# A change to a kernel

A Trainium2 kernel in raw Bass. Each change is traced through the code before it is run; then its result is given, and at the end why.

## The inputs

From the reference program:

~~~python
kernel_name = 'mk_decoder_preln_d1_seqx_r4_0ad0e3'
~~~

The reference program's inputs, by name, type and shape:

~~~text
x: float32 [8, 512, 256]
ctx_512: float32 [8, 512, 128]
L0_attn_W_qkv: float32 [768, 256]
L0_attn_b_qkv: float32 [768]
L0_attn_W_out: float32 [256, 256]
L0_attn_b_out: float32 [256]
L0_xattn_Wk: float32 [256, 256]
L0_xattn_bk: float32 [256]
L0_xattn_Wq: float32 [256, 256]
L0_xattn_bq: float32 [256]
L0_xattn_Wv: float32 [256, 256]
L0_xattn_bv: float32 [256]
L0_xattn_Wck: float32 [128, 256]
L0_xattn_bck: float32 [256]
L0_xattn_Wcq: float32 [256, 256]
L0_xattn_bcq: float32 [256]
L0_xattn_Wcv: float32 [128, 256]
L0_xattn_bcv: float32 [256]
L0_xattn_Wp: float32 [256, 256]
L0_xattn_bp: float32 [256]
L0_ffn_Wg: float32 [256, 16]
L0_ffn_w1: float32 [16, 256, 1024]
L0_ffn_w2: float32 [16, 1024, 256]
~~~

## The kernel

This version passes the check below. Parts that the changes do not touch are left out, as marked.

~~~python
from contextlib import ExitStack
import numpy as np
import concourse.bass as bass
from concourse import mybir
F32 = mybir.dt.float32
F16 = mybir.dt.float16
BF16 = mybir.dt.bfloat16
U32 = mybir.dt.uint32
ALU = mybir.AluOpType
ACT = mybir.ActivationFunctionType
AX_X = mybir.AxisListType.X
P = 128
NB, T, D, DC = 8, 512, 256, 128
H, HD = 16, 16
TT = T // P
FT = D // P
GH = 4
NG = H // GH
SLOTS = NG * TT * 2
S_UNITS = H * TT
RING_S = RING_K = 3
LEAD = 12
E, CAP, F = 16, NB * T // 16, 1024
FF = F // P
PART = 64
STACK = 3 * HD
MROWS = STACK + 2
PAIRS = H // 2
S_BANKS = ((1, 2), (0, 1), (2, 0)) * 10 + ((1, 2), (1, 0))
WSCALE = 16.0
MSCALE = 1024.0
SM_SCALE = HD ** -0.5
P_RING = 4
PACKED = 16 * 2 * FT
NO_ROW = 65536
NEG = -1e30
LN_EPS = 1e-5
def q_from(kind, kt):
    return kt * P if kind == "B" else 0
class Body:
    def __init__(self, kind, prev, nxt, nx2, n, dn=0, route=False):
        self.kind, self.prev, self.nxt, self.nx2, self.route = kind, prev, nxt, nx2, route
        self.parity = n % 2
        self.fin = prev if prev in ("A", "C") else None
        self.attn_slot = 16 if kind else 7
        self.ln_slot, self.norm_slot = (5, 9) if nx2 == "B" else (2, 6)
        self.load_slots = (6, 7, 8, 9, 11, 12, 15, 16) if kind else (2, 2, 3, 3, 4, 4, 5, 5)
        self.n, self.dn = n, dn
        self.base, self.stride, self.i = {}, {}, 0
    def at(self, sem, k=0):
        return self.base[sem] + self.i * self.stride.get(sem, 0) + k if self.stride.get(sem, 0) \
            else self.base[sem] + k
    def batch(self, ahead=0):
        n = self.n + ahead
        if n < NB:
            return n + self.dn * self.i if self.dn else n
        b = (n - NB) // 2
        return b + (self.dn // 2) * self.i if self.dn else b
# ... lines 59 to 100 left out
    def av(self, t):
        kind = self.kind if t >= 3 else self.prev
        if not kind:
            return None
        half = (t + 1) % 2
        unit = (t - 3 - half) % SLOTS
        first = q_from(kind, unit % 8 // 2)
        q0, q1 = max(first, half * T // 2), (half + 1) * T // 2
        return (t < 3, unit, q0, q1, q0 == first) if q0 < q1 else None
    def av_count(self, t):
        return sum(self.av(i) is not None for i in range(t + 1))
    def jobs(self):
        out = []
        if self.nxt:
            out += [(2, "v", 0), (4, "v", 1), (29, "negmax", 0)]
        if self.kind:
            out += [(5, "negmax", 1), (13, "negmax", 2), (21, "negmax", 3)]
        if self.nx2 == "A":
            out += [(6, "xT", 0), (7 if self.n < 0 else 8, "xT", 1)]
            out += [({-2: 9, -1: 17}[self.n] + 2 * j if self.n < 0 else 10 + 4 * j, "proj", j) for j in range(4)]
        if self.nx2 == "B":
            out += [(9, "xT", 0), (11, "xT", 1), (14, "proj", 0), (16, "proj", 1), (18, "proj", 2), (22, "proj", 3)]
        if self.nx2 == "C":
            out += [(7, "ctxT", 0), (9, "proj", 0), (11, "proj", 1), (14, "proj", 2), (17, "proj", 3)]
        if self.fin:
            out += [(23 + (self.nx2 == "B"), "out", 0), (27, "out", 1)] if self.kind else [(8, "out", 0), (9, "out", 1)]
        if self.route:
            out += [(19, "zT", 0), (20, "zT", 1), (22, "logits", 0), (25, "count", 0)]
        return sorted(out, key=lambda j: j[0])
    def freed(self, idx):
        if idx < 0:
            return ("rope_in" if self.n < 0 else "negmax_rows" if self.kind else "route_dve"), 0
        _, name, j = self.jobs()[idx]
        if name == "proj":
            return ("rope_in" if self.nx2 == "A" else "lo_out"), j + 1
        if name == "negmax":
            return "negmax_rows", (j if j else 4) if self.kind else 1
        return {"xT": ("xT_lo", j + 1), "ctxT": ("ctxT_lo", 1), "zT": ("zT_out", j + 1), "v": ("v_out", 2 * j + 2),
                "out": ("x_out", j + 1), "logits": ("route_dve", 2),
                "count": ("route_dve", 12)}[name]
ROUTE_STEPS = 18
LOADS = [(qk, hh, rows, kept) for qk, halves in ((0, ((0, 0, 1), (1, 0, 2))), (1, ((0, 0, 2), (2, 1, 1))))
# ... lines 143 to 170 left out
def stretches(eng, blocks):
    for times, bodies in blocks:
        if times == 1:
            for b in bodies:
                yield b
        else:
            with eng.Fori(0, times) as i:
                for b in bodies:
                    b.i = i
                    yield b
                    b.i = 0
def need(eng, sem, value):
    if not isinstance(value, int) or value > 0:
        eng.wait_ge(sem, value)
def build(nc, a):
    blocks, total = plan()
    ctx = ExitStack()
    with ctx:
        def sb(name, shape, dt):
            return ctx.enter_context(nc.sbuf_tensor(name, shape, dt))
        def sem(name):
            return ctx.enter_context(nc.semaphore(name))
        parts_dram = nc.dram_tensor("parts_scratch", [2, 2, 2, 2, HD, PAIRS * T], F16).ap()
        recip_dram = nc.dram_tensor("recip_scratch", [H, T], F32).ap()
        rows_dram = nc.dram_tensor("rows_scratch", [E * CAP, D], F32).ap()
        back_dram = nc.dram_tensor("back_scratch", [E * CAP, D + 2], F32).ap()
        psS = ctx.enter_context(nc.psum_tensor("psS", [P, RING_S, T], F32))
        psK = ctx.enter_context(nc.psum_tensor("psK", [P, RING_K, T], F32))
        psO = ctx.enter_context(nc.psum_tensor("psO", [P, T], F32))
        psM = ctx.enter_context(nc.psum_tensor("psM", [P, T], F32))
        X = sb("X", [P, NB, TT * D], F32)
# ... lines 202 to 204 left out
        V = sb("V", [P, 2, TT, H * 2 * HD], F32)
        parts = sb("parts", [P, 2, FT, 2, T], F16)
        xn = sb("xn", [P, TT, D], F32)
        xT = sb("xT", [P, 2, FT, T], F16)
        U = sb("U", [P, 2, T], F32)
# ... lines 210 to 227 left out
        ctxT = shared[:, 1536:2048].bitcast(F16).rearrange("p (a t) -> p a t", a=2)
        zT = shared[:, 2048:3072].rearrange("p (f t) -> p f t", f=FT)
        back = shared[:, 3072:3072 + TT * (D + 2)].rearrange("p (t d) -> p t d", t=TT)
# ... lines 231 to 252 left out
        scatter_to = sb("scatter_to", [P, TT], U32)
# ... lines 254 to 264 left out
        zeros = spare[:, 0:2048]
# ... lines 266 to 283 left out
        x0_in, x1_in, x_in, w_in, wqkv_in, bias_in, cst_in, w_hi, w_lo = (
            sem(n) for n in ("x0_in", "x1_in", "x_in", "w_in", "wqkv_in", "bias_in", "cst_in", "w_hi", "w_lo"))
        rows_zero, spare_set, stack_set, cst_set, v_ones, misc_set = (
            sem(n) for n in ("rows_zero", "spare_set", "stack_set", "cst_set", "v_ones", "misc_set"))
# ... lines 288 to 293 left out
        def s_unit(b, t, j):
            u = 2 * (t + LEAD) + j
            later = u >= S_UNITS
            return later, u % S_UNITS, 2 * t + j if b.kind else 2 * t + j - 2 * (SLOTS - LEAD)
        def pair_of(u):
            return u // 8, u % 8 // 2
        def has_s(b, later):
            return b.nxt if later else b.kind
        products = ((0, 0), (0, 1), (1, 0))
        def product(out, left, right, ks):
            steps = [(k, x, y) for k in ks for x, y in products]
            for k, x, y in steps:
                mm = nc.tensor.matmul(out, left(x, k), right(y, k), start=(k, x, y) == steps[0], stop=(k, x, y) == steps[-1])
            return mm
        def stack_of(parity, q_or_k):
            return stack[:, parity, q_or_k, :].rearrange("p (h t) -> p h t", h=PAIRS)
        def v_of(parity):
            return V[:, parity, :, :].rearrange("p k (h c) -> p k h c", h=H)
        def evacuated(b, t):
            if t == 2 and b.prev:
                return NG - 1
            return t // 8 - 1 if b.kind and t > 2 and t % 8 == 2 else None
        def expert_hi(act, e, c, loaded, which):
            src, dst, came, used, out = ((w1_sb[c], w1_parts[c], ew1_in[c], (hid_done, e * 4 - 4), w1_hi),
                                         (w2_sb[c], w2_parts[c], ew2_in[c], (y_done, e - 1), w2_hi))[which]
            act.wait_ge(came, loaded)
            need(act, *used)
            for k in range(2):
                n = src.shape[1] // 2
                o = nc.scalar.mul(dst[:, 0, n * k:n * (k + 1), :], src[:, n * k:n * (k + 1), :], WSCALE)
            o.then_inc(out, 1)
        block = ctx.enter_context(nc.Block())
        @block.sync
        def _(sp):
# ... lines 328 to 336 left out
            def load_rest():
                for n in range(2, NB):
                    sp.dma_start(X[:, n, :].rearrange("p (t d) -> p t d", t=TT),
                                 a["x"][n].rearrange("(t p) d -> p t d", p=P)).then_inc(x_in, 16)
            def load_weights():
                sp.dma_start(raw_o, a["W_out_T"].rearrange("(k p) n -> p k n", p=P)).then_inc(w_in, 16)
                for j, name in enumerate(("L0_xattn_Wq", "L0_xattn_Wk", "L0_xattn_Wv", "L0_xattn_Wcq")):
                    sp.dma_start(raw_x[:, j, :, :], a[name].rearrange("(k p) n -> p k n", p=P)).then_inc(w_in, 16)
                sp.dma_start(raw_c[:, 0, :], a["L0_xattn_Wck"]).then_inc(w_in, 16)
                sp.dma_start(raw_c[:, 1, :], a["L0_xattn_Wcv"]).then_inc(w_in, 16)
                sp.dma_start(raw_p, a["L0_xattn_Wp"].rearrange("(k p) n -> p k n", p=P)).then_inc(w_in, 16)
                sp.dma_start(wg[:, :, :], a["L0_ffn_Wg"].rearrange("(k p) n -> p k n", p=P)).then_inc(w_in, 16)
            rows_flat, back_flat = (d.rearrange("(p r) d -> p (r d)", p=P) for d in (rows_dram, back_dram))
            def clear(k):
                dst = rows_flat if k < 4 else back_flat
                n = 2048 if k < 8 else 64
                sp.dma_start(dst[:, 2048 * (k % 4 if k < 8 else 4):][:, 0:n], zeros[:, 0:n]).then_inc(rows_zero, 16)
            for b in stretches(sp, blocks):
                np_ = 1 - b.parity
                jobs = b.jobs()
                for t in range(SLOTS):
# ... lines 358 to 365 left out
                        for par in range(2):
                            for hh in range(2):
                                sp.dma_start(stack[PART * hh + STACK:PART * hh + MROWS, par, 1, :], mconst).then_inc(stack_set, 16)
                    if 1 <= b.n <= 5 and t in (19, 27) and 2 * b.n + t // 27 < 11:
                        sp.wait_ge(s["av_done"], b.at("av_done", b.av_count(t)))
                        clear(2 * b.n + t // 27 - 2)
                    if b.route and t == 14:
                        need(sp, s["x_out"], b.at("x_out", 2 if b.fin else 0))
                        gb = b.batch(-1) if b.kind is None else b.batch(-2)
                        sp.dma_start(a["out"][bass.ds(gb, 1)].rearrange("o (t p) d -> p (o t) d", p=P),
                                     X[:, bass.ds(gb, 1), :].rearrange("p o (t d) -> p (o t) d", t=TT)).then_inc(s["x_stored"], 16)
                    if t == 0 and b.nx2 == "C":
                        need(sp, s["ctxT_out"], b.at("ctxT_out"))
# ... lines 379 to 382 left out
                    for slot, name, g in jobs:
                        if name == "negmax" and t == slot:
                            sp.wait_ge(s["negmax_rows"], b.at("negmax_rows", g if b.kind and g else (4 if b.kind else 1)))
                            for part in range(2):
                                sp.dma_start(stack_of(b.parity if g else np_, 0)[STACK + part::PART, 2 * g:2 * g + 2, :],
                                             mrows[:, part, :]).then_inc(s[f"negmax_in_{g % 2}"], 16)
                    g = evacuated(b, t if t == 2 else t - 4)
                    if g is not None and t != 6:
# ... lines 391 to 408 left out
                    if b.nxt and t in b.load_slots:
                        sp.wait_ge(s["parts_stored"], b.at("parts_stored"))
                        if b.kind:
                            sp.wait_ge(s["av_done"], b.at("av_done", b.av_count(t)))
                        for i in [i for i, slot in enumerate(b.load_slots) if slot == t]:
                            qk, hh, at, (kept, n) = LOADS[i]
# ... lines 415 to 430 left out
                                sp.dma_start(parts_dram[b.parity, qk, ft, 1 - half if qk else half].rearrange("d (h t) -> h d t", h=PAIRS),
                                             parts[:, qk, ft, half, :]).then_inc(s["parts_stored"], 16)
                    if b.n == 23 and t == 16:
                        sp.wait_ge(rows_zero, 16 * 9)
                        for c in range(2):
                            sp.dma_start(w1_sb[c], a["L0_ffn_w1"][c].rearrange("(k p) f -> p k f", p=P)).then_inc(ew1_in[c], 16)
                            sp.dma_start(w2_sb[c], a["L0_ffn_w2"][c].rearrange("(k p) m -> p k m", p=P)).then_inc(ew2_in[c], 16)
            sp.wait_ge(s["scattered"], total["scattered"])
            def load_rows(e, c):
                sp.dma_start(rows_sb[c], rows_dram[bass.ds(e * CAP, CAP), :].rearrange("(s p) m -> p s m", p=P)
                             ).then_inc(rows_in[c], 16)
# ... lines 442 to 457 left out
        def _(pe):
            pe.wait_ge(cst_in, 16)
            pe.wait_ge(wqkv_in, 16 * 8)
            for b in stretches(pe, blocks):
# ... lines 462 to 468 left out
                for t in range(SLOTS):
# ... lines 470 to 485 left out
                    def maxima():
                        later, u, k = s_unit(b, t, 0)
                        kind = has_s(b, later)
                        if not kind:
                            return
                        par = np_ if later else b.parity
                        hp, qt = pair_of(u)
                        if later and u == 0:
                            if b.n in (-1, 0):
                                pe.wait_ge(stack_set, 16 * 4)
                            pe.wait_ge(s["stack_in"], b.at("stack_in", 16 * len(LOADS)))
                        need(pe, s["max_done"], b.at("max_done", k - 1))
                        n = (qt + 1) * P if kind == "B" else T
                        banks = S_BANKS[u // 2]
                        for hh in range(2):
                            rows = slice(PART * hh, PART * hh + STACK)
                            mm = nc.tensor.matmul(psS[:, banks[hh], 0:n], stack_of(par, 0)[rows, hp, qt * P:(qt + 1) * P],
                                                  stack_of(par, 1)[rows, hp, 0:n], start=True, stop=kind != "B",
                                                  skip_group_check=kind == "B")
                            if kind != "B":
                                mm.then_inc(s["scores_q"], 1)
                        if kind == "B":
                            for hh in range(2):
                                rows = slice(PART * hh, PART * (hh + 1))
                                nc.tensor.matmul(psS[:, banks[hh], n - P:n], unit_a[rows, :], mask_q[rows, :], start=False,
                                                 stop=False, skip_group_check=True)
                            for hh in range(2):
                                rows = slice(PART * hh, PART * (hh + 1))
                                mm = nc.tensor.matmul(psS[:, banks[hh], n - PART:n], unit_b[rows, :], mask_q[rows, 0:PART],
                                                      start=False, stop=True, skip_group_check=True)
                                mm.then_inc(s["scores_q"], 1)
                    def exponents():
                        if not b.kind:
                            return
                        g, kt, w = t // 8, t % 8 // 2, 2 * t
                        if t % 8 == 0:
                            pe.wait_ge(s[f"negmax_in_{g % 2}"], b.at(f"negmax_in_{g % 2}", (0, 32, 32, 64)[g]))
                        need(pe, s["exp_done"], b.at("exp_done", w - 1))
                        q0 = q_from(b.kind, kt)
                        hp = 2 * g + t % 2
                        banks = S_BANKS[t]
                        for hh in range(2):
                            rows = slice(PART * hh, PART * hh + MROWS)
                            mm = nc.tensor.matmul(psK[:, banks[hh], q0:T], stack_of(b.parity, 1)[rows, hp, kt * P:(kt + 1) * P],
                                                  stack_of(b.parity, 0)[rows, hp, q0:T],
                                                  start=True, stop=b.kind != "B", skip_group_check=b.kind == "B")
                            if b.kind != "B":
                                mm.then_inc(s["scores_k"], 1)
                        if b.kind == "B":
                            for hh in range(2):
                                rows = slice(PART * hh, PART * (hh + 1))
                                nc.tensor.matmul(psK[:, banks[hh], q0:q0 + PART], unit_a[rows, :], mask_k[rows, PART:P], start=False,
                                                 stop=False, skip_group_check=True)
                            for hh in range(2):
                                rows = slice(PART * hh, PART * (hh + 1))
                                mm = nc.tensor.matmul(psK[:, banks[hh], q0:q0 + P], unit_b[rows, :], mask_k[rows, :], start=False,
                                                      stop=True, skip_group_check=True)
                                mm.then_inc(s["scores_k"], 1)
                    maxima()
                    exponents()
                    for idx, (slot, name, j) in enumerate(jobs):
                        if slot != t:
                            continue
                        freed = b.freed(idx - 1)
                        need(pe, s[freed[0]], b.at(*freed))
                        if name == "xT" or name == "zT":
                            route = name == "zT"
                            ln_no = int(b.nx2 in ("A", "B")) + 1 if route else 1
# ... lines 554 to 559 left out
                                mm = nc.tensor.transpose(psM[:, tt * P:(tt + 1) * P], ctx_sb[:, tt, :], ident)
                        elif name == "proj":
                            ft, qk = j // 2, j % 2
                            if j == 0 and b.nx2 != "C":
                                pe.wait_ge(s["xT_lo"], b.at("xT_lo", 2))
                                if b.n < 0:
                                    pe.wait_ge(w_lo, 1)
# ... lines 567 to 570 left out
                            else:
                                def w(x, k):
                                    if b.nx2 == "A":
                                        return wqkv[:, x, k, qk * D + ft * P:qk * D + (ft + 1) * P]
                                    return wx[:, 3 if b.nx2 == "C" else qk, x, k, ft * P:(ft + 1) * P]
                                mm = product(psM[:, :], w, lambda y, k: xT[:, y, k, :], range(FT))
                        elif name == "v":
                            for i in range(2):
                                tt = 2 * j + i
                                out = psM[:, i * D:(i + 1) * D]
                                if b.nxt == "C":
# ... lines 582 to 587 left out
                        elif name == "negmax":
                            k = j if b.kind and j else (4 if b.kind else 1)
                            g = j if b.kind else 0
                            pe.wait_ge(s["max_done"], b.at("max_done", 2 * (8 * ((j or 4) - 1) + 4) if b.kind else 16))
                            mm = nc.tensor.transpose(psM[0:TT * GH, 0:P], negmax[:, g % 2, :], ident)
                        elif name == "out":
                            pe.wait_ge(s["attn_out"], b.at("attn_out", 1))
                            w = wo1 if b.fin == "A" else wp
                            for i in range(2):
                                tt = 2 * j + i
                                mm = product(psM[:, i * D:(i + 1) * D], lambda x, k: attn[:, x, k, tt * P:(tt + 1) * P],
                                             lambda y, k: w[:, y, k, :], range(FT))
                        elif name == "logits":
                            pe.wait_ge(s["zT_out"], b.at("zT_out", 2))
                            pe.wait_ge(w_in, 16 * 9)
                            for tt in range(TT):
                                for k in range(FT):
                                    mm = nc.tensor.matmul(psM[:, tt * E:(tt + 1) * E], zT[:, k, tt * P:(tt + 1) * P],
                                                          wg[:, k, :], start=k == 0, stop=k == FT - 1)
# ... lines 607 to 610 left out
                                    w = tri if o == tt else ones_bf[:, :]
                                    mm = nc.tensor.matmul(psM[:, tt * E:(tt + 1) * E], w, onehot[:, o * E:(o + 1) * E],
                                                          start=o == 0, stop=o == min(tt, TT - 1))
                        mm.then_inc(s["jobs_done"], 1)
            pe.wait_ge(s["route_dve"], total["route_dve"])
            pe.wait_ge(s["av_out"], total["av_out"])
            def transpose_rows(c, loaded, free):
                pe.wait_ge(rows_in[c], loaded)
                need(pe, rows_lo, free)
                for m in range(FT):
                    for st in range(2):
                        mm = nc.tensor.transpose(psR[c][:, m * CAP + st * P:m * CAP + (st + 1) * P],
                                                 rows_sb[c][:, st, m * P:(m + 1) * P], ident)
                mm.then_inc(rowsT_done, 1)
            def hidden(e, c):
                pe.wait_ge(w1_lo, e + 1)
                pe.wait_ge(rows_lo, e + 1)
                for f2 in range(FF // 2):
                    need(pe, hid_lo, e * 4 + f2 - 3)
                    for i in range(2):
                        f = 2 * f2 + i
                        mm = product(psH[f2][:, i * CAP:(i + 1) * CAP], lambda x, k: w1_parts[c][:, x, k, f * P:(f + 1) * P],
                                     lambda y, k: rowsT[c][:, y, k, :], range(FT))
                    mm.then_inc(hid_done, 1)
            def output(e, c, free):
                pe.wait_ge(w2_lo, e + 1)
                pe.wait_ge(hid_lo, e * 4 + 4)
                need(pe, y_out, free)
                for st in range(2):
                    mm = product(psY[c][:, st * D:(st + 1) * D], lambda x, f: hT[c][:, x, f, st * P:(st + 1) * P],
                                 lambda y, f: w2_parts[c][:, y, f, :], range(FF))
                mm.then_inc(y_done, 1)
# ... lines 643 to 748 left out
            def rows_high(e, c):
                act.wait_ge(rowsT_done, e + 1)
                need(act, hid_done, e * 4 - 4)
                nc.scalar.copy(rowsT[c][:, 0, :, :], psR[c].rearrange("p (m s) -> p m s", m=FT)).then_inc(rows_hi, 1)
            def relu_high(e, c, f2):
                act.wait_ge(hid_done, e * 4 + f2 + 1)
                if f2 == 0:
                    need(act, y_done, e - 1)
                nc.scalar.activation(hT[c][:, 0, 2 * f2:2 * f2 + 2, :], psH[f2].rearrange("p (f s) -> p f s", f=2), ACT.Relu
                                     ).then_inc(hid_hi, 1)
            def step(e, c, loaded, ahead=True):
                relu_high(e, c, 0)
                if ahead:
                    expert_hi(act, e + 1, 1 - c, loaded, 0)
                for f2 in range(1, 4):
                    relu_high(e, c, f2)
                if ahead:
                    rows_high(e + 1, 1 - c)
                    expert_hi(act, e + 1, 1 - c, loaded, 1)
# ... lines 768 to 778 left out
        def _(dve):
# ... lines 780 to 782 left out
            def expert_lo(e, c, which):
                src, dst, hi, out = ((w1_sb[c], w1_parts[c], w1_hi, w1_lo), (w2_sb[c], w2_parts[c], w2_hi, w2_lo))[which]
                dve.wait_ge(hi, e + 1)
                nc.vector.scalar_tensor_tensor(out=dst[:, 1, :, :], in0=src, scalar=WSCALE, in1=dst[:, 0, :, :],
                                               op0=ALU.mult, op1=ALU.subtract).then_inc(out, 1)
            def split_low(high, low, k):
                dve.wait_ge(w_hi, k)
                nc.vector.scalar_tensor_tensor(out=low[0], in0=low[1], scalar=WSCALE, in1=high[0],
                                               op0=ALU.mult, op1=ALU.subtract).then_inc(w_lo, 1)
# ... lines 792 to 820 left out
            for b in stretches(dve, blocks):
# ... lines 822 to 824 left out
                for t in range(SLOTS):
# ... lines 826 to 889 left out
                    for idx, (slot, name, j) in enumerate(jobs):
# ... lines 891 to 922 left out
                        elif name == "out":
                            dve.wait_ge(s["jobs_done"], done)
                            need(dve, s["x_bias"], b.at("x_bias", 0))
                            xs = X[:, bass.ds(b.batch(-1), 1), 2 * j * D:2 * (j + 1) * D].rearrange("p o d -> p (o d)")
                            nc.vector.scalar_tensor_tensor(out=xs, in0=psM[:, :], scalar=1.0 / WSCALE, in1=xs,
                                                           op0=ALU.mult, op1=ALU.add).then_inc(s["x_out"], 1)
                    if b.route:
                        layernorm(b, b.batch(-1) if b.kind is None else b.batch(-2), t, 12, ln + 1)
                        def chain(ins, k):
                            ins.then_inc(s["route_dve"], 1)
                            dve.wait_ge(s["route_dve"], b.at("route_dve", k))
                        def wide(j):
                            return rt[:, j, :].rearrange("p (t e) -> p t e", e=E)
                        def over(j):
                            return rs[:, j, :, None].to_broadcast([P, TT, E])
                        gb = b.batch(-1) if b.kind is None else b.batch(-2)
                        idx = [i for i, job in enumerate(jobs) if job[1] == "logits"][0]
                        if t == 22:
                            dve.wait_ge(s["jobs_done"], b.at("jobs_done", idx + 1))
                            logits = psM[:, 0:TT * E].rearrange("p (t e) -> p t e", e=E)
                            chain(nc.vector.tensor_reduce(rs[:, 0, :], logits, AX_X, ALU.max), 1)
                            chain(nc.vector.tensor_tensor(wide(0), logits, over(0), ALU.subtract), 2)
                        if t == 23:
                            dve.wait_ge(s["route_exp"], b.at("route_exp", 1))
                            chain(nc.vector.tensor_reduce(rs[:, 1, :], wide(1), AX_X, ALU.add), 3)
                            chain(nc.vector.reciprocal(rs[:, 2, :], rs[:, 1, :]), 4)
# ... lines 949 to 953 left out
                            chain(nc.vector.tensor_reduce(rs[:, 4, :], wide(4), AX_X, ALU.min), 9)
                            chain(nc.vector.tensor_tensor(wide(5), wide(4), over(4), ALU.is_equal), 10)
                            nc.vector.tensor_copy(onehot[:, :], rt[:, 5, :]).then_inc(s["onehot_out"], 1)
                        if t == 25:
                            dve.wait_ge(s["jobs_done"], b.at("jobs_done", idx + 2))
                            before = psM[:, 0:TT * E].rearrange("p (t e) -> p t e", e=E)
                            chain(nc.vector.tensor_tensor(wide(0), before, filled[:, None, :].to_broadcast([P, TT, E]), ALU.add), 11)
                            chain(nc.vector.tensor_tensor(filled[:, :], psM[:, TT * E:(TT + 1) * E], filled[:, :], ALU.add), 12)
# ... lines 962 to 974 left out
            def rows_low(e, c):
                dve.wait_ge(rows_hi, e + 1)
                nc.vector.tensor_tensor(rowsT[c][:, 1, :, :], psR[c].rearrange("p (m s) -> p m s", m=FT), rowsT[c][:, 0, :, :],
                                        ALU.subtract).then_inc(rows_lo, 1)
            def relu_low(e, c, split=False):
                for f2 in range(FF // 2):
                    if split and f2 == 1:
                        expert_lo(e + 1, 1 - c, 0)
                    dve.wait_ge(hid_hi, e * 4 + f2 + 1)
                    nc.vector.scalar_tensor_tensor(out=hT[c][:, 1, 2 * f2:2 * f2 + 2, :], in0=psH[f2].rearrange("p (f s) -> p f s", f=2),
                                                   scalar=0.0, in1=hT[c][:, 0, 2 * f2:2 * f2 + 2, :],
                                                   op0=ALU.max, op1=ALU.subtract).then_inc(hid_lo, 1)
            def result(e, c, loaded, put):
                dve.wait_ge(back_in[c], loaded)
                dve.wait_ge(y_done, e + 1)
                need(dve, put_done[c], put)
                nc.vector.tensor_scalar(put_to[:, c, :], back_sb[c][:, :, D + 1], -1.0, float(NO_ROW), ALU.mult, ALU.add)
                for st in range(2):
                    o = nc.vector.scalar_tensor_tensor(out=eo_sb[c][:, st, :], in0=psY[c][:, st * D:(st + 1) * D],
                                                       scalar=back_sb[c][:, st, D:D + 1], in1=back_sb[c][:, st, 0:D],
                                                       op0=ALU.mult, op1=ALU.add)
                o.then_inc(y_out, 1)
            def step(e, c, loaded, put):
                relu_low(e, c, split=True)
                rows_low(e + 1, 1 - c)
                result(e - 1, 1 - c, loaded, put)
                expert_lo(e + 1, 1 - c, 1)
# ... lines 1002 to 1013 left out
        def _(pool):
# ... lines 1015 to 1019 left out
            def rstd_of(b, k):
                need(pool, s["ln_var"], b.at("ln_var", k))
                nc.gpsimd.tensor_tensor(rstd[:, :], lnt[:, 6, :], minus_half[:, :], ALU.pow).then_inc(s["ln_rstd"], 1)
            for b in stretches(pool, blocks):
                jobs = b.jobs()
                ln = int(b.nx2 in ("A", "B"))
                for t in range(SLOTS):
# ... lines 1027 to 1039 left out
                        nc.gpsimd.tensor_tensor(attn_b if b.prev == "B" else recipB[:, :, :], packed[:, :, :],
                                                recipB[:, :, :], ALU.mult).then_inc(s["attn_mul"], 1)
# ... lines 1042 to 1049 left out
                    for slot, name, j in jobs:
                        if name == "proj" and b.nx2 == "A":
                            if t == slot + 1:
                                pool.wait_ge(s["rope_in"], b.at("rope_in", j + 1))
                                if j > 1 or b.n < 0:
                                    need(pool, s["rope_out"], b.at("rope_out", j - 1))
                                nc.gpsimd.tensor_tensor(rope_c[:, j % 2, :], rope_x[:, j % 2, :], rope_cs[:, 0, :], ALU.mult
                                                        ).then_inc(s["rope_cos"], 1)
                                pool.wait_ge(s["rope_cos"], b.at("rope_cos", j + 1))
                                pool.wait_ge(s[f"swap_in_{j % 2}"], b.at(f"swap_in_{j % 2}", 32 * (j // 2 + 1)))
                                nc.gpsimd.tensor_tensor(rope_s[:, j % 2, :], rope_s[:, j % 2, :], rope_cs[:, 1, :], ALU.mult
                                                        ).then_inc(s["rope_sin"], 1)
                                pool.wait_ge(s["rope_sin"], b.at("rope_sin", j + 1))
                                nc.gpsimd.tensor_tensor(rope_s[:, j % 2, :], rope_s[:, j % 2, :], rope_c[:, j % 2, :], ALU.add
                                                        ).then_inc(s["rope_out"], 1)
                            if t == slot + (5 if b.n < 0 else 7):
                                pool.wait_ge(s["hi_out"], b.at("hi_out", j + 1))
                                nc.gpsimd.tensor_tensor(parts[:, j % 2, j // 2, 1, :], rope_s[:, j % 2, :], parts[:, j % 2, j // 2, 0, :],
                                                        ALU.subtract).then_inc(s["lo_out"], 1)
# ... lines 1069 to 1073 left out
                        gb = b.batch(-1) if b.kind is None else b.batch(-2)
                        nc.gpsimd.tensor_copy(back[:, :, 0:D], X[:, bass.ds(gb, 1), :].rearrange("p o (t d) -> p (o t) d", t=TT)
                                              ).then_inc(s["back_set"], 1)
                    if b.route and t == 28:
                        pool.wait_ge(s["index_out"], b.at("index_out", 1))
                        nc.gpsimd.tensor_tensor(back[:, :, D], rs[:, 3, :], gate_scale[:, :], ALU.mult).then_inc(s["gate_set"], 1)
                        pool.wait_ge(rows_zero, 16 * 9)
                        pool.wait_ge(s["gate_set"], b.at("gate_set", 1))
                        for tt in range(TT):
                            nc.gpsimd.indirect_dma_start(
                                out=rows_dram[:, :], out_offset=bass.IndirectOffsetOnAxis(ap=scatter_to[:, tt:tt + 1], axis=0),
                                in_=xn[:, tt, :], in_offset=None, bounds_check=E * CAP - 1, oob_is_err=False
                            ).then_inc(s["scattered"], 16)
                        for tt in range(TT):
                            nc.gpsimd.indirect_dma_start(
                                out=back_dram[:, :], out_offset=bass.IndirectOffsetOnAxis(ap=scatter_to[:, tt:tt + 1], axis=0),
                                in_=back[:, tt, :], in_offset=None, bounds_check=E * CAP - 1, oob_is_err=False
                            ).then_inc(s["back_scattered"], 16)
            out_rows_dram = a["out"].rearrange("n t d -> (n t) d")
            def load_back(e):
                nc.gpsimd.dma_start(back_sb[e % 2], back_dram[e * CAP:(e + 1) * CAP, :].rearrange("(s p) m -> p s m", p=P)
                                    ).then_inc(back_in[e % 2], 16)
            pool.wait_ge(s["back_scattered"], total["back_scattered"])
            pool.wait_ge(s["av_out"], total["av_out"])
            for e in range(2):
                load_back(e)
            pool.wait_ge(s["x_stored"], total["x_stored"])
            for e in range(E):
                c = e % 2
                pool.wait_ge(y_out, e + 1)
                if e + 2 < E:
                    load_back(e + 2)
# ... lines 1106 to 1110 left out
def _constants():
# ... lines 1112 to 1115 left out
    before = (i[:, None] < i[None, :]).astype(np.float32)
    number = np.tile(np.arange(E, dtype=np.float32), (P, TT))
# ... lines 1118 to 1125 left out
def kernel(**inputs):
# ... lines 1127 to 1141 left out
    for name, v in arrays.items():
        feed[f"in_{name}_dram"] = v
        aps[name] = nc.dram_tensor(f"in_{name}_dram", v.shape, _mybir.dt.from_np(v.dtype), kind="ExternalInput").ap()
    aps["out"] = nc.dram_tensor("out_0_dram", (NB, T, D), _mybir.dt.from_np(_np.dtype("float32")), kind="ExternalOutput").ap()
# ... lines 1146 to 1149 left out
~~~

## The check

Each version is built for the chip and then run in the instruction-level simulator with its race detector on. The run must end, and the outputs must be finite and agree with the reference within bounds. A version can fail by a data race, a semaphore race, a deadlock, NaN or inf, wrong values, a read of memory that it has not written, or a refusal by the build. The simulator fills memory that was never written with NaN and refuses most reads of bytes that still belong to an earlier tile.

## Change 1, to the kernel above

~~~diff
--- before.py
+++ after.py
@@ -43,7 +43,9 @@
         self.parity = n % 2
         self.fin = prev if prev in ("A", "C") else None
         self.attn_slot = 16 if kind else 7
-        self.ln_slot, self.norm_slot = (5, 9) if nx2 == "B" else (2, 6)
+        self.ln_slot, self.norm_slot = 2, (9 if nx2 == "B" else 6)
+        self.logits_slot, self.count_slot = (20, 23) if kind else (22, 25)
+        self.scatter_slots = (25, 26, 27, 28, 29, 30, 31, 31) if kind else (28,) * 8
         self.load_slots = (6, 7, 8, 9, 11, 12, 15, 16) if kind else (2, 2, 3, 3, 4, 4, 5, 5)
         self.n, self.dn = n, dn
         self.base, self.stride, self.i = {}, {}, 0
@@ -115,18 +117,25 @@
             out += [(2, "v", 0), (4, "v", 1), (29, "negmax", 0)]
         if self.kind:
             out += [(5, "negmax", 1), (13, "negmax", 2), (21, "negmax", 3)]
+        if self.nx2 in ("A", "B"):
+            out += [(6, "xT", 0), (7 if self.n < 0 else 8, "xT", 1)]
         if self.nx2 == "A":
-            out += [(6, "xT", 0), (7 if self.n < 0 else 8, "xT", 1)]
-            out += [({-2: 9, -1: 17}[self.n] + 2 * j if self.n < 0 else 10 + 4 * j, "proj", j) for j in range(4)]
+            out += [({-2: 9, -1: 17}[self.n] + 2 * j if self.n < 0 else 11 + 4 * j, "proj", j) for j in range(4)]
         if self.nx2 == "B":
-            out += [(9, "xT", 0), (11, "xT", 1), (14, "proj", 0), (16, "proj", 1), (18, "proj", 2), (22, "proj", 3)]
+            out += [((11, 15, 18, 23)[j], "proj", j) for j in range(4)]
         if self.nx2 == "C":
-            out += [(7, "ctxT", 0), (9, "proj", 0), (11, "proj", 1), (14, "proj", 2), (17, "proj", 3)]
+            out += [(6, "ctxT", 0), (9, "proj", 0), (11, "proj", 1), (15, "proj", 2), (25 if self.route else 17, "proj", 3)]
         if self.fin:
-            out += [(23 + (self.nx2 == "B"), "out", 0), (27, "out", 1)] if self.kind else [(8, "out", 0), (9, "out", 1)]
+            first = 24 if self.nx2 in ("C", None) else 25 if self.nx2 == "A" else 26
+            out += [(first, "out", 0), (28 if self.nx2 in ("A", "B") else 27, "out", 1)] if self.kind else [(8, "out", 0), (9, "out", 1)]
         if self.route:
-            out += [(19, "zT", 0), (20, "zT", 1), (22, "logits", 0), (25, "count", 0)]
+            first = 17 if self.kind else 19
+            out += [(first, "zT", 0), (first + 1, "zT", 1), (self.logits_slot, "logits", 0), (self.count_slot, "count", 0)]
         return sorted(out, key=lambda j: j[0])
+    def parted(self, name, j):
+        if not self.kind or name not in ("v", "out", "proj", "logits"):
+            return False
+        return name != "proj" or not (self.nx2 == "C" and j % 2 == 1)
     def freed(self, idx):
         if idx < 0:
             return ("rope_in" if self.n < 0 else "negmax_rows" if self.kind else "route_dve"), 0
@@ -300,9 +309,9 @@
         def has_s(b, later):
             return b.nxt if later else b.kind
         products = ((0, 0), (0, 1), (1, 0))
-        def product(out, left, right, ks):
+        def product(out, left, right, ks, part=slice(None)):
             steps = [(k, x, y) for k in ks for x, y in products]
-            for k, x, y in steps:
+            for k, x, y in steps[part]:
                 mm = nc.tensor.matmul(out, left(x, k), right(y, k), start=(k, x, y) == steps[0], stop=(k, x, y) == steps[-1])
             return mm
         def stack_of(parity, q_or_k):
@@ -346,11 +355,13 @@
                 sp.dma_start(raw_c[:, 1, :], a["L0_xattn_Wcv"]).then_inc(w_in, 16)
                 sp.dma_start(raw_p, a["L0_xattn_Wp"].rearrange("(k p) n -> p k n", p=P)).then_inc(w_in, 16)
                 sp.dma_start(wg[:, :, :], a["L0_ffn_Wg"].rearrange("(k p) n -> p k n", p=P)).then_inc(w_in, 16)
-            rows_flat, back_flat = (d.rearrange("(p r) d -> p (r d)", p=P) for d in (rows_dram, back_dram))
+            rows_flat = rows_dram.rearrange("(p r) d -> p (r d)", p=P)
             def clear(k):
-                dst = rows_flat if k < 4 else back_flat
-                n = 2048 if k < 8 else 64
-                sp.dma_start(dst[:, 2048 * (k % 4 if k < 8 else 4):][:, 0:n], zeros[:, 0:n]).then_inc(rows_zero, 16)
+                sp.dma_start(rows_flat[:, 512 * k:512 * (k + 1)], zeros[:, 0:512]).then_inc(rows_zero, 16)
+            def clear_index():
+                with nc.allow_non_contiguous_dma("the index column alone, once"):
+                    sp.dma_start(back_dram.rearrange("(p r) d -> p r d", p=P)[:, :, D:D + 2],
+                                 zeros[:, 0:64].rearrange("p (r d) -> p r d", d=2)).then_inc(rows_zero, 16)
             for b in stretches(sp, blocks):
                 np_ = 1 - b.parity
                 jobs = b.jobs()
@@ -366,9 +377,12 @@
                         for par in range(2):
                             for hh in range(2):
                                 sp.dma_start(stack[PART * hh + STACK:PART * hh + MROWS, par, 1, :], mconst).then_inc(stack_set, 16)
-                    if 1 <= b.n <= 5 and t in (19, 27) and 2 * b.n + t // 27 < 11:
+                    if 1 <= b.n <= 4 and t in (18, 20, 24, 26):
                         sp.wait_ge(s["av_done"], b.at("av_done", b.av_count(t)))
-                        clear(2 * b.n + t // 27 - 2)
+                        clear(4 * (b.n - 1) + (18, 20, 24, 26).index(t))
+                    if b.n == 5 and t == 18:
+                        sp.wait_ge(s["av_done"], b.at("av_done", b.av_count(t)))
+                        clear_index()
                     if b.route and t == 14:
                         need(sp, s["x_out"], b.at("x_out", 2 if b.fin else 0))
                         gb = b.batch(-1) if b.kind is None else b.batch(-2)
@@ -431,7 +445,7 @@
                                 sp.dma_start(parts_dram[b.parity, qk, ft, 1 - half if qk else half].rearrange("d (h t) -> h d t", h=PAIRS),
                                              parts[:, qk, ft, half, :]).then_inc(s["parts_stored"], 16)
                     if b.n == 23 and t == 16:
-                        sp.wait_ge(rows_zero, 16 * 9)
+                        sp.wait_ge(rows_zero, 16 * 17)
                         for c in range(2):
                             sp.dma_start(w1_sb[c], a["L0_ffn_w1"][c].rearrange("(k p) f -> p k f", p=P)).then_inc(ew1_in[c], 16)
                             sp.dma_start(w2_sb[c], a["L0_ffn_w2"][c].rearrange("(k p) m -> p k m", p=P)).then_inc(ew2_in[c], 16)
@@ -544,10 +558,13 @@
                     maxima()
                     exponents()
                     for idx, (slot, name, j) in enumerate(jobs):
-                        if slot != t:
+                        parted = b.parted(name, j)
+                        if t not in (slot - int(parted), slot):
                             continue
-                        freed = b.freed(idx - 1)
-                        need(pe, s[freed[0]], b.at(*freed))
+                        begins, ends = t == slot - int(parted), t == slot
+                        if begins:
+                            freed = b.freed(idx - 1)
+                            need(pe, s[freed[0]], b.at(*freed))
                         if name == "xT" or name == "zT":
                             route = name == "zT"
                             ln_no = int(b.nx2 in ("A", "B")) + 1 if route else 1
@@ -560,7 +577,7 @@
                                 mm = nc.tensor.transpose(psM[:, tt * P:(tt + 1) * P], ctx_sb[:, tt, :], ident)
                         elif name == "proj":
                             ft, qk = j // 2, j % 2
-                            if j == 0 and b.nx2 != "C":
+                            if j == 0 and b.nx2 != "C" and begins:
                                 pe.wait_ge(s["xT_lo"], b.at("xT_lo", 2))
                                 if b.n < 0:
                                     pe.wait_ge(w_lo, 1)
@@ -573,9 +590,10 @@
                                     if b.nx2 == "A":
                                         return wqkv[:, x, k, qk * D + ft * P:qk * D + (ft + 1) * P]
                                     return wx[:, 3 if b.nx2 == "C" else qk, x, k, ft * P:(ft + 1) * P]
-                                mm = product(psM[:, :], w, lambda y, k: xT[:, y, k, :], range(FT))
+                                mm = product(psM[:, :], w, lambda y, k: xT[:, y, k, :], range(FT),
+                                             slice(0 if begins else 3, 6 if ends else 3))
                         elif name == "v":
-                            for i in range(2):
+                            for i in range(0 if begins else 1, 2 if ends else 1):
                                 tt = 2 * j + i
                                 out = psM[:, i * D:(i + 1) * D]
                                 if b.nxt == "C":
@@ -591,16 +609,18 @@
                             pe.wait_ge(s["max_done"], b.at("max_done", 2 * (8 * ((j or 4) - 1) + 4) if b.kind else 16))
                             mm = nc.tensor.transpose(psM[0:TT * GH, 0:P], negmax[:, g % 2, :], ident)
                         elif name == "out":
-                            pe.wait_ge(s["attn_out"], b.at("attn_out", 1))
+                            if begins:
+                                pe.wait_ge(s["attn_out"], b.at("attn_out", 1))
                             w = wo1 if b.fin == "A" else wp
-                            for i in range(2):
+                            for i in range(0 if begins else 1, 2 if ends else 1):
                                 tt = 2 * j + i
                                 mm = product(psM[:, i * D:(i + 1) * D], lambda x, k: attn[:, x, k, tt * P:(tt + 1) * P],
                                              lambda y, k: w[:, y, k, :], range(FT))
                         elif name == "logits":
-                            pe.wait_ge(s["zT_out"], b.at("zT_out", 2))
-                            pe.wait_ge(w_in, 16 * 9)
-                            for tt in range(TT):
+                            if begins:
+                                pe.wait_ge(s["zT_out"], b.at("zT_out", 2))
+                                pe.wait_ge(w_in, 16 * 9)
+                            for tt in range(0 if begins else 2, TT if ends else 2):
                                 for k in range(FT):
                                     mm = nc.tensor.matmul(psM[:, tt * E:(tt + 1) * E], zT[:, k, tt * P:(tt + 1) * P],
                                                           wg[:, k, :], start=k == 0, stop=k == FT - 1)
@@ -611,7 +631,8 @@
                                     w = tri if o == tt else ones_bf[:, :]
                                     mm = nc.tensor.matmul(psM[:, tt * E:(tt + 1) * E], w, onehot[:, o * E:(o + 1) * E],
                                                           start=o == 0, stop=o == min(tt, TT - 1))
-                        mm.then_inc(s["jobs_done"], 1)
+                        if ends:
+                            mm.then_inc(s["jobs_done"], 1)
             pe.wait_ge(s["route_dve"], total["route_dve"])
             pe.wait_ge(s["av_out"], total["av_out"])
             def transpose_rows(c, loaded, free):
@@ -937,12 +958,12 @@
                             return rs[:, j, :, None].to_broadcast([P, TT, E])
                         gb = b.batch(-1) if b.kind is None else b.batch(-2)
                         idx = [i for i, job in enumerate(jobs) if job[1] == "logits"][0]
-                        if t == 22:
+                        if t == b.logits_slot:
                             dve.wait_ge(s["jobs_done"], b.at("jobs_done", idx + 1))
                             logits = psM[:, 0:TT * E].rearrange("p (t e) -> p t e", e=E)
                             chain(nc.vector.tensor_reduce(rs[:, 0, :], logits, AX_X, ALU.max), 1)
                             chain(nc.vector.tensor_tensor(wide(0), logits, over(0), ALU.subtract), 2)
-                        if t == 23:
+                        if t == b.logits_slot + 1:
                             dve.wait_ge(s["route_exp"], b.at("route_exp", 1))
                             chain(nc.vector.tensor_reduce(rs[:, 1, :], wide(1), AX_X, ALU.add), 3)
                             chain(nc.vector.reciprocal(rs[:, 2, :], rs[:, 1, :]), 4)
@@ -954,8 +975,9 @@
                             chain(nc.vector.tensor_reduce(rs[:, 4, :], wide(4), AX_X, ALU.min), 9)
                             chain(nc.vector.tensor_tensor(wide(5), wide(4), over(4), ALU.is_equal), 10)
                             nc.vector.tensor_copy(onehot[:, :], rt[:, 5, :]).then_inc(s["onehot_out"], 1)
-                        if t == 25:
-                            dve.wait_ge(s["jobs_done"], b.at("jobs_done", idx + 2))
+                        if t == b.count_slot:
+                            done = [i for i, job in enumerate(jobs) if job[1] == "count"][0] + 1
+                            dve.wait_ge(s["jobs_done"], b.at("jobs_done", done))
                             before = psM[:, 0:TT * E].rearrange("p (t e) -> p t e", e=E)
                             chain(nc.vector.tensor_tensor(wide(0), before, filled[:, None, :].to_broadcast([P, TT, E]), ALU.add), 11)
                             chain(nc.vector.tensor_tensor(filled[:, :], psM[:, TT * E:(TT + 1) * E], filled[:, :], ALU.add), 12)
@@ -1074,21 +1096,22 @@
                         gb = b.batch(-1) if b.kind is None else b.batch(-2)
                         nc.gpsimd.tensor_copy(back[:, :, 0:D], X[:, bass.ds(gb, 1), :].rearrange("p o (t d) -> p (o t) d", t=TT)
                                               ).then_inc(s["back_set"], 1)
-                    if b.route and t == 28:
+                    if b.route and t == b.scatter_slots[0]:
                         pool.wait_ge(s["index_out"], b.at("index_out", 1))
                         nc.gpsimd.tensor_tensor(back[:, :, D], rs[:, 3, :], gate_scale[:, :], ALU.mult).then_inc(s["gate_set"], 1)
-                        pool.wait_ge(rows_zero, 16 * 9)
+                        pool.wait_ge(rows_zero, 16 * 17)
                         pool.wait_ge(s["gate_set"], b.at("gate_set", 1))
-                        for tt in range(TT):
+                    if b.route:
+                        for part in [i for i, slot in enumerate(b.scatter_slots) if slot == t]:
+                            if b.kind:
+                                pool.wait_ge(s["av_done"], b.at("av_done", b.av_count(t)))
+                            tt = part % TT
+                            to, rows, done = ((rows_dram, xn, s["scattered"]) if part < TT else
+                                              (back_dram, back, s["back_scattered"]))
                             nc.gpsimd.indirect_dma_start(
-                                out=rows_dram[:, :], out_offset=bass.IndirectOffsetOnAxis(ap=scatter_to[:, tt:tt + 1], axis=0),
-                                in_=xn[:, tt, :], in_offset=None, bounds_check=E * CAP - 1, oob_is_err=False
-                            ).then_inc(s["scattered"], 16)
-                        for tt in range(TT):
-                            nc.gpsimd.indirect_dma_start(
-                                out=back_dram[:, :], out_offset=bass.IndirectOffsetOnAxis(ap=scatter_to[:, tt:tt + 1], axis=0),
-                                in_=back[:, tt, :], in_offset=None, bounds_check=E * CAP - 1, oob_is_err=False
-                            ).then_inc(s["back_scattered"], 16)
+                                out=to[:, :], out_offset=bass.IndirectOffsetOnAxis(ap=scatter_to[:, tt:tt + 1], axis=0),
+                                in_=rows[:, tt, :], in_offset=None, bounds_check=E * CAP - 1, oob_is_err=False
+                            ).then_inc(done, 16)
             out_rows_dram = a["out"].rearrange("n t d -> (n t) d")
             def load_back(e):
                 nc.gpsimd.dma_start(back_sb[e % 2], back_dram[e * CAP:(e + 1) * CAP, :].rearrange("(s p) m -> p s m", p=P)
~~~

### Trace

1. The hunks, in the diff's order.
 - `Body`: `ln_slot` becomes 2 everywhere, `norm_slot` stays 9 or 6, and `logits_slot`, `count_slot` and `scatter_slots` are new.
 - `jobs()`: psM jobs move, among them xT for "B" to 6 and 8, zT to 17 and 18, logits to 20, count to 23, and "C" proj 3 to 25 on a route body.
 - `parted()`: new; it names the jobs spread over two slots.
 - `product`: takes a slice of its steps.
 - Sync: 16 clears of 512 columns for `rows_dram`. `clear_index` zeroes only columns D:D+2 of `back_dram`. The count becomes 17.
 - PE: a parted job starts at `slot - 1` and increments `jobs_done` only at its end.
 - DVE: route slots become attributes, and the count wait looks up its own index.
 - Pool: scatters are spread over slots 25 to 31 and wait on `av_done`.

2. `product` has two values of k and three pairs, so six steps. First part: slice(0, 3), start on step 0. Second part: slice(3, 6), stop on step 5. An unparted call takes slice(0, 6). The flags still compare against the whole list, so one group runs across two slots. The matmuls in between go to psS, psK or psO. The Trainium skill's PSUM page says a first matmul clears bits only in its own bank and quadrants, so the open psM group keeps its sum.

3. Can another psM job fall inside a parted one?
 - Kind C route body with nxt B and nx2 C: v 2 and 4, negmax 5, ctxT 6, proj 9, 11, 15 and 25, negmax 13, zT 17 and 18, logits 20, negmax 21, count 23, negmax 29.
 - Parted spans are 1-2, 3-4, 8-9, 14-15 and 19-20. None contains another job.
 - Body with nx2 B and a finish: proj spans 10-11, 14-15, 17-18 and 22-23, out spans 25-26 and 27-28. negmax at 13, 21 and 29 stays outside.
 - Body with nx2 A: proj 11, 15, 19, 23 and out 25, 28. The span 24-25 begins after 23.
 No span is crossed.

4. Does a first part overwrite a psM result still being read? `if begins:` waits on `b.freed(idx - 1)` ahead of its first matmul. At t=1 the wait is `negmax_rows, 0`, the previous body's job at 29. At t=19 logits waits for `zT_out`. The second part adds to the same unread result. This closes.

5. Loop bounds for parted v and out: begin gives range(0, 1), end range(1, 2). Logits gives range(0, 2), then range(2, 4). Odd "C" projections are excluded from `parted`, in line with their separate branch. `mm` always exists where `if ends` uses it.

6. Does the DVE count wait see the right increment? In the kind C body negmax 21 lies between logits and count, so `idx + 2` would name negmax. The new `done` takes count's own index plus one. At kind None it equals `idx + 2`. Closed by that line.

7. Slot dependencies. DVE at 21 waits for `route_exp`, whose ScalarE producer is left out. The users of `norm_slot` and the body of `layernorm` are also left out, so whether xT at 6 precedes the normalisation cannot be seen. The printed route call passes only a start, 12, with zT at 17, and "A" uses start 2 with xT at 6; start 2 for "B" fits that spacing. No cycle follows from printed lines.

8. Pool scatters: `scatter_slots` has eight entries; parts 0 to 3 go from `xn` to `rows_dram`, parts 4 to 7 from `back` to `back_dram`. For kind C they fall at 25, 26, 27, 28, 29, 30, 31, 31. Each adds 16, four per semaphore per body, as before. The first visit waits for `index_out`, 16 * 17 of `rows_zero` and `gate_set`; later visits follow on the same queue. The indirect DMAs keep their bounds check.

9. Count of clears: bodies n = 1 to 4, four slots each, give k = 0 to 15. A partition holds 4096 / 128 = 32 rows of 256, which is 8192 columns, and 16 * 512 = 8192. All of `rows_dram` is written. Body 5 adds one, so 17 increments of 16 match both waits. The index clear writes 32 rows by 2 columns from zeros 0:64; shapes agree.

10. Who writes `back_dram` columns 0:256 before they are read? Formerly clears 4 to 8 wrote all 32 * 258 = 8256 columns per partition. Now the clear covers columns 256 and 257 only. The rest come solely from the scatter, for rows that received a token. There are 4096 tokens and 16 * 256 = 4096 slots, so any expert over capacity drops tokens and leaves empty rows elsewhere. Only a perfectly even routing fills all of them.

11. What reads an empty row? `load_back(e)` copies all 256 rows of an expert with all columns into `back_sb`. `result` then runs `in0=psY..., scalar=back_sb[..., D:D+1], in1=back_sb[c][:, st, 0:D]` with multiply and add. For an empty row the gate is 0 and in1 comes from never-written memory, NaN in the simulator.

12. Does that NaN reach the output? Column D+1 is zero there, so `put_to` is 65536, past the 4096 output rows. If the left-out put skips such indices, as the scatters do, the row is dropped. The NaN stays in its own row, because this is elementwise work; `rows_dram`, which enters transposes and matmuls, is fully cleared. The output would then be right, yet NaN still arises on the way.

13. Weighing. The splitting, slot moves and counts close on printed lines, with the left-out slot users as an open risk. The strongest finding is the removed clear of the `back_dram` body: expert 0's first `result` would meet NaN if it has an empty row, and a later expert otherwise. The forecast is a NaN on the way. The main route to a pass is a check that looks only at outputs, where the out-of-range `put_to` hides these rows.

Verdict before the run: it produces NaN or inf (chance of passing: 42 in 100).

### Result

The version produced NaN or inf.

~~~text
NonfiniteError: back_scratch has 25856 nan elements, 39.14728682170542%
~~~

## Trying a fix

Step 10 found it. The message's 25856 elements are 101 rows of D = 256; the percentage implies 66048 = 256 * 258, one `load_back` block. `clear_index` leaves those columns unwritten. Repair must zero them before the scatters; pairing back clears with `clear(k)` keeps the small pieces.

~~~diff
--- before.py
+++ after.py
@@ -356,11 +356,8 @@
                 sp.dma_start(raw_p, a["L0_xattn_Wp"].rearrange("(k p) n -> p k n", p=P)).then_inc(w_in, 16)
                 sp.dma_start(wg[:, :, :], a["L0_ffn_Wg"].rearrange("(k p) n -> p k n", p=P)).then_inc(w_in, 16)
-            rows_flat = rows_dram.rearrange("(p r) d -> p (r d)", p=P)
+            rows_flat, back_flat = (d.rearrange("(p r) d -> p (r d)", p=P) for d in (rows_dram, back_dram))
             def clear(k):
                 sp.dma_start(rows_flat[:, 512 * k:512 * (k + 1)], zeros[:, 0:512]).then_inc(rows_zero, 16)
-            def clear_index():
-                with nc.allow_non_contiguous_dma("the index column alone, once"):
-                    sp.dma_start(back_dram.rearrange("(p r) d -> p r d", p=P)[:, :, D:D + 2],
-                                 zeros[:, 0:64].rearrange("p (r d) -> p r d", d=2)).then_inc(rows_zero, 16)
+                sp.dma_start(back_flat[:, 516 * k:516 * (k + 1)], zeros[:, 0:516]).then_inc(rows_zero, 16)
             for b in stretches(sp, blocks):
                 np_ = 1 - b.parity
@@ -381,7 +378,4 @@
                         sp.wait_ge(s["av_done"], b.at("av_done", b.av_count(t)))
                         clear(4 * (b.n - 1) + (18, 20, 24, 26).index(t))
-                    if b.n == 5 and t == 18:
-                        sp.wait_ge(s["av_done"], b.at("av_done", b.av_count(t)))
-                        clear_index()
                     if b.route and t == 14:
                         need(sp, s["x_out"], b.at("x_out", 2 if b.fin else 0))
@@ -446,5 +440,5 @@
                                              parts[:, qk, ft, half, :]).then_inc(s["parts_stored"], 16)
                     if b.n == 23 and t == 16:
-                        sp.wait_ge(rows_zero, 16 * 17)
+                        sp.wait_ge(rows_zero, 16 * 32)
                         for c in range(2):
                             sp.dma_start(w1_sb[c], a["L0_ffn_w1"][c].rearrange("(k p) f -> p k f", p=P)).then_inc(ew1_in[c], 16)
@@ -1100,5 +1094,5 @@
                         pool.wait_ge(s["index_out"], b.at("index_out", 1))
                         nc.gpsimd.tensor_tensor(back[:, :, D], rs[:, 3, :], gate_scale[:, :], ALU.mult).then_inc(s["gate_set"], 1)
-                        pool.wait_ge(rows_zero, 16 * 17)
+                        pool.wait_ge(rows_zero, 16 * 32)
                         pool.wait_ge(s["gate_set"], b.at("gate_set", 1))
                     if b.route:
~~~

Sixteen pieces of 516 columns cover 8256 = 32 * 258 per partition, index columns included. With 16 row clears they give 32 increments of 16, matching both waits. The pieces are disjoint and end before body 5, so `zeros` is needed no longer than before. An empty row then reads zeros and its `put_to` stays 65536. The remaining risk is a value error or race from the moved slots, which the stopped run may have hidden. Chance of passing: 87 in 100.

The patched version passed the check.

The pass confirms that every byte `load_back` reads is now written, and that the moved slots and split products stand. The patch cures the fault; it was not run on a chip. It gives up the clear of the index columns alone: all 258 columns of `back_dram` are zeroed again, in sixteen pieces of 516 columns. The pairing of two clears per slot was not tested apart from the rest.

## Why change 1 failed

The rule that decides is the check's own: memory that was never written holds NaN, and a load counts every byte it copies, whether or not a later step discards it. Before the change, clears 4 to 8 wrote all of `back_dram`, so rows that no token reached read as zeros.

On a chip likely only the checker objects. An empty row has 0 in column D+1, so `put_to` is 65536, past the 4096 output rows. The put is left out, but the patched version computes the same index for empty rows. Stale bytes stay in their own row through the elementwise step.

The trace in hindsight. Steps 10 and 11 decided it: the data columns come solely from the scatter, and `load_back(e)` copies every row.

One claim is false. Step 13 says "expert 0's first `result` would meet NaN if it has an empty row". The message names `back_scratch`, and its total is one 256 × 258 load, so the NaN is met at the DMA's read, ahead of `result`; the expert is not named.

The result settles step 13's doubt that a check of outputs alone might let the version pass. It does not settle the left-out `layernorm` and `route_exp` lines of step 7; the patched version keeps those slots and passes. Step 12's skipped put rested on left-out lines.

To carry over. When a clear of a scratch buffer is narrowed, compare the bytes still written with the full extent of every later load, counting rows that the data-dependent scatter leaves empty, even if those rows are discarded afterwards.
